# Per-head sums of squares for q and k in the attention phase: matmul shape, PSUM layout and step counts

A Trainium2 kernel in raw Bass, reviewed for correctness before it was run.

## The reference

~~~python
import numpy as np
import jax
import jax.numpy as jnp
def _softmax(x, axis=-1):
    return jax.nn.softmax(x, axis=axis)
def _gelu(x):
    return jax.nn.gelu(x, approximate=True)
def _silu(x):
    return jax.nn.silu(x)
def _sigmoid(x):
    return jax.nn.sigmoid(x)
def _layernorm(x, axis=-1, eps=1e-05):
    m = jnp.mean(x, axis=axis, keepdims=True)
    v = jnp.var(x, axis=axis, keepdims=True)
    return (x - m) / jnp.sqrt(v + eps)
def _scatter_add(tgt, idx, src, axis=0):
    return tgt.at[idx].add(src)
def _segment_sum(src, seg, n):
    return jax.ops.segment_sum(src, seg, n)
kernel_name = 'mk_prb_d1_jaxref_r8_355042'
def setup_inputs(seed: int=0):
    np.random.seed(seed)
    _w = jnp.asarray
    def _L0_attn_setup():
        import jax, jax.numpy as jnp
        import numpy as np
        from jax import lax
        B, S, HID = (4, 256, 256)
        NH, DK, DV = (32, 64, 64)
        KDIM, VDIM = (NH * DK, NH * DV)
        CONV_DIM = 2 * KDIM + VDIM
        K_CONV = 4
        EPS = 1e-06
        def _l2norm(x):
            return x * lax.rsqrt(jnp.sum(x * x, -1, keepdims=True) + EPS)
        key = jax.random.key(seed)
        ks = jax.random.split(key, 8)
        return {'hidden_states': jax.random.normal(ks[0], (B, S, HID), jnp.float32), 'w_qkvz': jax.random.normal(ks[1], (2 * KDIM + 2 * VDIM, HID), jnp.float32) * 0.02, 'w_ba': jax.random.normal(ks[2], (2 * NH, HID), jnp.float32) * 0.02, 'conv_w': jax.random.normal(ks[3], (CONV_DIM, 1, K_CONV), jnp.float32) * 0.5, 'A_log': jnp.log(jax.random.uniform(ks[4], (NH,), jnp.float32, 0.1, 16.0)), 'dt_bias': jnp.ones((NH,), jnp.float32), 'norm_weight': jnp.ones((DV,), jnp.float32), 'w_out': jax.random.normal(ks[5], (HID, VDIM), jnp.float32) * 0.02}
    _L0_attn_in = _L0_attn_setup()
    def _L0_ffn_setup():
        import jax, jax.numpy as jnp
        import numpy as np
        HIDDEN = 256
        INTER = 1024
        SCALE = 64.0
        def fwht(x):
            orig_shape = x.shape
            n = orig_shape[-1]
            x = x.reshape(-1, n)
            h = 1
            while h < n:
                x = x.reshape(-1, n // (2 * h), 2, h)
                a, b = (x[:, :, 0, :], x[:, :, 1, :])
                x = jnp.stack([a + b, a - b], axis=2).reshape(-1, n)
                h *= 2
            return (x / jnp.sqrt(jnp.asarray(n, x.dtype))).reshape(orig_shape)
        key = jax.random.key(seed)
        ks = jax.random.split(key, 8)
        inp = jax.random.normal(ks[0], (4, 256, HIDDEN), dtype=jnp.float32)
        SU_ug = jnp.where(jax.random.bernoulli(ks[1], 0.5, (HIDDEN,)), 1.0, -1.0).astype(jnp.float32)
        SU_dp = jnp.where(jax.random.bernoulli(ks[2], 0.5, (INTER,)), 1.0, -1.0).astype(jnp.float32)
        Wscale_ug = jax.random.uniform(ks[3], (2 * INTER,), jnp.float32, 0.5, 1.5)
        Wscale_dp = jax.random.uniform(ks[4], (HIDDEN,), jnp.float32, 0.5, 1.5)
        W_up = jax.random.normal(ks[5], (INTER, HIDDEN), dtype=jnp.float32) * 0.02
        W_gate = jax.random.normal(ks[6], (INTER, HIDDEN), dtype=jnp.float32) * 0.02
        W_down = jax.random.normal(ks[7], (HIDDEN, INTER), dtype=jnp.float32) * 0.02
        return {'input': inp, 'SU_ug': SU_ug, 'SU_dp': SU_dp, 'Wscale_ug': Wscale_ug, 'Wscale_dp': Wscale_dp, 'W_up': W_up, 'W_gate': W_gate, 'W_down': W_down}
    _L0_ffn_in = _L0_ffn_setup()
    _d = {'L0_attn_hidden_states': _L0_attn_in['hidden_states'], 'L0_attn_w_qkvz': _L0_attn_in['w_qkvz'], 'L0_attn_w_ba': _L0_attn_in['w_ba'], 'L0_attn_conv_w': _L0_attn_in['conv_w'], 'L0_attn_A_log': _L0_attn_in['A_log'], 'L0_attn_dt_bias': _L0_attn_in['dt_bias'], 'L0_attn_norm_weight': _L0_attn_in['norm_weight'], 'L0_attn_w_out': _L0_attn_in['w_out'], 'L0_ffn_SU_ug': _L0_ffn_in['SU_ug'], 'L0_ffn_SU_dp': _L0_ffn_in['SU_dp'], 'L0_ffn_Wscale_ug': _L0_ffn_in['Wscale_ug'], 'L0_ffn_Wscale_dp': _L0_ffn_in['Wscale_dp'], 'L0_ffn_W_up': _L0_ffn_in['W_up'], 'L0_ffn_W_gate': _L0_ffn_in['W_gate'], 'L0_ffn_W_down': _L0_ffn_in['W_down']}
    _x0 = _d['L0_attn_hidden_states']
    _d['L0_attn_hidden_states'] = jax.random.normal(jax.random.fold_in(jax.random.key(seed), 1), (4, 256, 256), dtype=_x0.dtype)
    del _x0
    return _d
def reference(L0_attn_hidden_states, L0_attn_w_qkvz, L0_attn_w_ba, L0_attn_conv_w, L0_attn_A_log, L0_attn_dt_bias, L0_attn_norm_weight, L0_attn_w_out, L0_ffn_SU_ug, L0_ffn_SU_dp, L0_ffn_Wscale_ug, L0_ffn_Wscale_dp, L0_ffn_W_up, L0_ffn_W_gate, L0_ffn_W_down):
    def _L0_attn_ref(hidden_states, w_qkvz, w_ba, conv_w, A_log, dt_bias, norm_weight, w_out):
        import jax, jax.numpy as jnp
        import numpy as np
        from jax import lax
        B, S, HID = (4, 256, 256)
        NH, DK, DV = (32, 64, 64)
        KDIM, VDIM = (NH * DK, NH * DV)
        CONV_DIM = 2 * KDIM + VDIM
        K_CONV = 4
        EPS = 1e-06
        def _l2norm(x):
            return x * lax.rsqrt(jnp.sum(x * x, -1, keepdims=True) + EPS)
        Bsz, Sl, _ = hidden_states.shape
        qkvz = (hidden_states @ w_qkvz.T).reshape(Bsz, Sl, NH, 2 * DK + 2 * DV)
        q, k, v, z = jnp.split(qkvz, [DK, 2 * DK, 2 * DK + DV], axis=-1)
        ba = (hidden_states @ w_ba.T).reshape(Bsz, Sl, NH, 2)
        b, a = (ba[..., 0], ba[..., 1])
        mixed = jnp.concatenate([q.reshape(Bsz, Sl, -1), k.reshape(Bsz, Sl, -1), v.reshape(Bsz, Sl, -1)], -1)
        mixed = jnp.swapaxes(mixed, 1, 2)
        mixed = lax.conv_general_dilated(mixed, conv_w, (1,), [(K_CONV - 1, 0)], dimension_numbers=('NCH', 'OIH', 'NCH'), feature_group_count=CONV_DIM)
        mixed = jnp.swapaxes(mixed, 1, 2)
        qf, kf, vf = jnp.split(mixed, [KDIM, 2 * KDIM], axis=-1)
        q = qf.reshape(Bsz, Sl, NH, DK)
        k = kf.reshape(Bsz, Sl, NH, DK)
        v = vf.reshape(Bsz, Sl, NH, DV)
        g = -jnp.exp(A_log) * jax.nn.softplus(a + dt_bias)
        beta = jax.nn.sigmoid(b)
        q = _l2norm(q) * DK ** (-0.5)
        k = _l2norm(k)
        qs = jnp.moveaxis(q, 1, 0)
        ks_ = jnp.moveaxis(k, 1, 0)
        vs = jnp.moveaxis(v, 1, 0)
        gs = jnp.moveaxis(g, 1, 0)
        bs = jnp.moveaxis(beta, 1, 0)
        def step(Sstate, xs):
            q_t, k_t, v_t, g_t, b_t = xs
            Sstate = Sstate * jnp.exp(g_t)[..., None, None]
            kv = jnp.einsum('bhk,bhkv->bhv', k_t, Sstate)
            delta = (v_t - kv) * b_t[..., None]
            Sstate = Sstate + k_t[..., :, None] * delta[..., None, :]
            o_t = jnp.einsum('bhk,bhkv->bhv', q_t, Sstate)
            return (Sstate, o_t)
        S0 = jnp.zeros((Bsz, NH, DK, DV), q.dtype)
        _, o = lax.scan(step, S0, (qs, ks_, vs, gs, bs))
        o = jnp.moveaxis(o, 0, 1)
        var = jnp.mean(o * o, -1, keepdims=True)
        o = o * lax.rsqrt(var + EPS) * norm_weight * jax.nn.sigmoid(z)
        return o.reshape(Bsz, Sl, VDIM) @ w_out.T
    def _L0_ffn_ref(input, SU_ug, SU_dp, Wscale_ug, Wscale_dp, W_up, W_gate, W_down):
        import jax, jax.numpy as jnp
        import numpy as np
        HIDDEN = 256
        INTER = 1024
        SCALE = 64.0
        def fwht(x):
            orig_shape = x.shape
            n = orig_shape[-1]
            x = x.reshape(-1, n)
            h = 1
            while h < n:
                x = x.reshape(-1, n // (2 * h), 2, h)
                a, b = (x[:, :, 0, :], x[:, :, 1, :])
                x = jnp.stack([a + b, a - b], axis=2).reshape(-1, n)
                h *= 2
            return (x / jnp.sqrt(jnp.asarray(n, x.dtype))).reshape(orig_shape)
        n = SU_ug.shape[0]
        x = input.reshape(-1, n)
        x = fwht(x * SU_ug) / SCALE
        x_up = x @ W_up.T * (Wscale_ug[:INTER] * SCALE)
        x_gate = x @ W_gate.T * (Wscale_ug[INTER:] * SCALE)
        x = jax.nn.silu(x_gate) * x_up
        x = fwht(x * SU_dp) / SCALE
        x = x @ W_down.T * (Wscale_dp * SCALE)
        return x.reshape(input.shape)
    x = L0_attn_hidden_states
    xn = _layernorm(x, axis=-1)
    x = x + _L0_attn_ref(xn, L0_attn_w_qkvz, L0_attn_w_ba, L0_attn_conv_w, L0_attn_A_log, L0_attn_dt_bias, L0_attn_norm_weight, L0_attn_w_out) + _L0_ffn_ref(xn, L0_ffn_SU_ug, L0_ffn_SU_dp, L0_ffn_Wscale_ug, L0_ffn_Wscale_dp, L0_ffn_W_up, L0_ffn_W_gate, L0_ffn_W_down)
    return x
_drawn_inputs = setup_inputs
def setup_inputs(seed=0):
    import zlib
    import numpy as np
    out = dict(_drawn_inputs(seed))
    spreads = {'L0_attn_dt_bias': (1.0, 0.6), 'L0_attn_norm_weight': (1.0, 0.6)}
    factors = {'L0_ffn_Wscale_ug': 4.227,
     'L0_ffn_Wscale_dp': 5.881,
     'L0_attn_w_ba': 8.0,
     'L0_attn_A_log': 3.889}
    for name, (base, spread) in spreads.items():
        noise = np.random.default_rng([zlib.crc32(name.encode()), seed]).standard_normal(out[name].shape)
        drawn = base * np.exp(spread * noise) if base else spread * noise
        out[name] = jnp.asarray(drawn.astype(out[name].dtype))
    for name, factor in factors.items():
        out[name] = (out[name] * factor).astype(out[name].dtype)
    return out
~~~

## The kernel before

This version passed the check below.

Parts that the change does not touch are left out, as marked.

~~~python
from contextlib import ExitStack
import numpy as np
import concourse.bass as bass
from concourse import mybir
from concourse.alu_op_type import AluOpType as ALU
F32 = mybir.dt.float32
BF16 = mybir.dt.bfloat16
ACT = mybir.ActivationFunctionType
AX = mybir.AxisListType
P = 128
B, S, HID = 4, 256, 256
NH, D = 32, 64
NTOK = B * S
KC = HID // P
PAIRS = NH // 2
C = 64
NCH = S // C
UNITS = B * NCH
TT = NTOK // P
INTER = 1024
IT = INTER // P
BASE = 16
EPS = 1e-6
LN_EPS = 1e-5
GATE_FLOOR = -104.0
CONST = {}
_at = 0
for _name, _n in (("ident", P), ("eye", C), ("cum", C), ("strict_bd", P), ("cum_bd", P), ("swap", P),
                  ("neg", C), ("hsel", 2), ("base", C), ("base_d", C), ("merge", C), ("diag", BASE),
                  ("tinit", BASE), ("sel", BASE * P), ("had", P), ("half", UNITS), ("neghalf", UNITS)):
    CONST[_name] = (_at, _at + _n)
    _at += _n
NCONST = _at
def constants():
    c = np.zeros((P, NCONST), np.float32)
    def put(name, x):
        c[:, CONST[name][0]:CONST[name][1]] = x
    r, i = np.arange(P)[:, None], np.arange(C)[None, :]
    cc = np.arange(P)[None, :]
    j = r % C
    put("ident", r == cc)
    put("eye", j == i)
    put("cum", j <= i)
    put("strict_bd", (r // C == cc // C) & (r % C > cc % C))
    put("cum_bd", (r // C == cc // C) & (r % C <= cc % C))
    put("swap", r // C != cc // C)
    put("neg", np.where(j > i, -1e30, 0.0))
    put("hsel", r // C == np.arange(2)[None, :])
    same = j // BASE == i // BASE
    put("base", same & (j < i))
    put("base_d", same)
    put("merge", (j // (2 * BASE) == i // (2 * BASE)) & (j // BASE < i // BASE))
    m = np.arange(BASE)[None, :]
    put("diag", r % BASE == m)
    put("tinit", np.where(r % BASE == m, np.where(m == 0, 1.0, -1.0), 0.0))
    put("sel", np.concatenate([(r // BASE == cc // BASE) & (r % BASE == row) for row in range(BASE)], axis=1))
    bits = np.array([[bin(a & b).count("1") % 2 for b in range(P)] for a in range(P)])
    put("had", 1.0 - 2.0 * bits)
    put("half", 0.5)
    put("neghalf", -0.5)
    return c
def build(nc, x, wqkvz, wba, conv, alog, dtb, nw, wout, su_ug, su_dp, ws_up, ws_gate, ws_dp,
          wup, wgate, wdown, consts, out):
    with ExitStack() as keep:
        def sb(name, shape, dt=F32, ctx=keep):
            return ctx.enter_context(nc.sbuf_tensor(name, [P] + shape, dt))
        def sem(name):
            return keep.enter_context(nc.semaphore(name))
        bank = [keep.enter_context(nc.psum_tensor(f"bank{i}", [P, 512], F32)) for i in range(8)]
        cst = sb("cst", [NCONST])
        def k(name):
            return cst[:, CONST[name][0]:CONST[name][1]]
        xnT = sb("xnT", [KC, NTOK])
        scal = sb("scal", [PAIRS, 4, UNITS])
        negb = sb("negb", [C], BF16)
        identb = sb("identb", [P], BF16)
        yacc = sb("yacc", [TT, HID])
        setup_and_ffn(nc, sem, sb, bank, k, cst, xnT, scal, negb, identb, yacc,
# ... lines 79 to 82 left out
def setup_and_ffn(nc, sem, sb, bank, k, cst, xnT, scal, negb, identb, yacc,
                  x, wba, alog, dtb, su_ug, su_dp, ws_up, ws_gate, ws_dp,
                  wup, wgate, wdown, consts):
    with ExitStack() as ctx:
# ... lines 87 to 116 left out
        with nc.Block() as block:
            @block.sync
            def _(sp):
# ... lines 120 to 123 left out
                for h in range(2):
                    rows = slice(h * C, h * C + C)
                    for m, src in enumerate((alog, dtb)):
                        sp.dma_start(ah[rows, m, :], src[1 - h:2 - h, :].broadcast_to([C, PAIRS])).then_inc(gate_in, 16)
                sp.dma_start(wdT[:, 0, :, :], wdown).then_inc(ffn_in, 16)
                for v, src in ((su, su_ug), (sd, su_dp), (wsu, ws_up), (wsg, ws_gate)):
# ... lines 130 to 133 left out
            NFFN = 16 * 8
            @block.vector
            def _(dve):
# ... lines 137 to 143 left out
                dve.wait_ge(x_in, 32)
                step(nc.vector.tensor_reduce(st[:, 0, :], xs[:], AX.X, ALU.add))
                step(nc.vector.tensor_scalar(st[:, 1, :], st[:, 0, :], 1.0 / HID, None, ALU.mult))
                step(nc.vector.tensor_tensor(xc[:], xs[:], over(st[:, 1, :], HID), ALU.subtract))
                step(nc.vector.tensor_tensor(xq[:], xc[:], xc[:], ALU.mult))
                step(nc.vector.tensor_reduce(st[:, 2, :], xq[:], AX.X, ALU.add))
                step(nc.vector.tensor_scalar(st[:, 0, :], st[:, 2, :], 1.0 / HID, LN_EPS, ALU.mult, ALU.add))
                steps["var"] = count[0]
                dve.wait_ge(rstd_done, 1)
                step(nc.vector.tensor_tensor(xs[:], xc[:], over(st[:, 3, :], HID), ALU.mult))
                steps["xn"] = count[0]
                dve.wait_ge(const_in, 16)
                step(nc.vector.tensor_copy(negb[:], k("neg")))
                step(nc.vector.tensor_copy(identb[:], k("ident")))
                for q in range(1, 4, 2):
# ... lines 159 to 222 left out
            @block.gpsimd
            def _(pool):
                pool.wait_ge(const_in, 16)
                pool.wait_ge(v_step, steps["var"])
                nc.gpsimd.tensor_tensor(st[:, 3, :], st[:, 0, :], k("neghalf")[:, 0:TT], ALU.pow).then_inc(rstd_done, 1)
            @block.scalar
# ... lines 229 to 256 left out
            def _(pe):
# ... lines 258 to 281 left out
                for m in range(4):
                    nc.tensor.matmul(bank[4 + m][:], k("had"), wdT[:, 0, 2 * m:2 * m + 2, :], start=True, stop=True).then_inc(wd_ready, 1)
                pe.wait_ge(wd_used, 4)
                pe.wait_ge(v_step, steps["g"])
                nc.tensor.matmul(bank[5][:, 0:256], k("cum_bd"), ga[:, 7, :, :], start=True, stop=True)
                nc.tensor.matmul(bank[5][:, 256:512], k("strict_bd"), ga[:, 7, :, :], start=True, stop=True).then_inc(cum_ready, 1)
                pe.wait_ge(xh_done, 4)
                for n in range(2 * IT):
# ... lines 290 to 308 left out
def attention(nc, sem, sb, bank, k, xnT, scal, negb, identb, yacc, wqkvz, conv, wout, nw):
    with ExitStack() as ctx:
# ... lines 311 to 313 left out
        SW = S + C
        NB = BASE
# ... lines 316 to 320 left out
        AT = tmp("AT", [2, B, NCH, C])
        ME = tmp("ME", [2, B, NCH, C])
        X = tmp("X", [UNITS, NB])
# ... lines 324 to 326 left out
        R = tmp("R", [2, 2, UNITS, C])
# ... lines 328 to 338 left out
        XT = tmp("XT", [UNITS, NB])
        Tb = tmp("Tb", [UNITS, NB])
        prod = tmp("prod", [UNITS, NB])
        UT = tmp("UT", [B, 2, NCH, C])
        ET = tmp("ET", [2, NCH, C])
        EH = tmp("EH", [2, NCH, C // 2])
        LA = tmp("LA", [2, UNITS, C])
# ... lines 346 to 363 left out
        DG, GR, TR = bank[2], bank[3], bank[4]
        XY, Z = [bank[5], bank[6]], bank[7]
# ... lines 366 to 369 left out
        NBLK = 2 * (P // NB)
# ... lines 371 to 377 left out
        NLOAD = len(loads)
        def slot(h, c):
            return (c - 1) % NCH if h == 0 else c
        def cols(h, w):
            a = (w + (h == 0)) * C
            return slice(a, a + C)
# ... lines 384 to 398 left out
        def steps(do, kinds, n, q):
# ... lines 400 to 453 left out
            one("M.state.0")
            one("A.at.2")
            one("M.delta.1")
            one("A.val.2")
# ... lines 458 to 464 left out
            one("M.state.2")
            one("A.at.3")
            one("M.turn.0")
            one("M.delta.3")
# ... lines 469 to 493 left out
        with nc.Block() as block:
            @block.sync
            def _(sp):
                def load(m, q):
# ... lines 498 to 504 left out
                    wait(sp, lb_done, m * 6 * B)
                    sl = slice(m, m + 1) if isinstance(m, int) else bass.ds(m, 1)
                    sp.dma_start(sc[:, q], scal[:, sl].rearrange("p o k u -> p (o k) u")).then_inc(sc_in, 16)
                for h in range(2):
# ... lines 509 to 511 left out
            def _(pe):
                def alone():
                    pe.sem_inc(turn, 1)
                def proj(m, q, i):
# ... lines 516 to 532 left out
                def turned(m, b, which, done):
                    for w in range(NCH):
                        last = nc.tensor.transpose(TR[:, w * P:w * P + P], kq[:, which, b, w * C:w * C + P], k("ident"))
                    last.then_inc(done, 1)
                def gate(m, q, b):
                    g = m * B + b
                    pe.wait_ge(gm_done, g + 1)
                    wait(pe, gexp_done, g)
                    nc.tensor.matmul(DG[:, 0:W4], k("strict_bd"), gm[:, b % 2], start=True, stop=False)
                    nc.tensor.matmul(DG[:, 0:W4], identb[:], each(negb[:]), start=False, stop=True)
                    nc.tensor.matmul(DG[:, W4:2 * W4], k("swap"), gm[:, b % 2], start=True, stop=True).then_inc(dg_done, 1)
                    pe.wait_ge(wrap_done, m * 2 + b // 2 + 1)
                    if b % 2 == 0:
                        pe.wait_ge(qs_done, m * 2 + b // 2 + 1)
                    else:
                        pe.wait_ge(v_done, 2 * g)
                    turned(m, b, 0, trk_done)
                def gram(m, q, b):
                    g = m * B + b
                    pe.wait_ge(wrap_done, m * 2 + b // 2 + 1)
                    wait(pe, pt_done, 2 * g)
                    alone()
                    for w in range(NCH):
                        for h in range(2):
                            last = nc.tensor.matmul(GR[tok[h], w * P:w * P + P], kq[dk[h], 0, b, cols(h, w)], kq[dk[h], 0:2, b, cols(h, w)],
                                                    start=True, stop=True)
                    last.then_inc(gram_done, 1)
                def val(m, q, b):
                    pe.wait_ge(kc_done, 2 * (m * B + b) + 2)
                    turned(m, b, 2, trv_done)
                def ksq(m, q, j):
                    pe.wait_ge(sqq_done, m * 2 + j + 1)
                    if j == 0:
                        wait(pe, xt_done, m)
                    else:
                        pe.wait_ge(v_done, (m * 2 + 1) * B)
                    for r in range(2):
                        for w in range(NCH):
                            nc.tensor.matmul(TR[:, 2 * (r * NCH + w):2 * (r * NCH + w) + 2], sqq[:, 0, r, w * C:w * C + P], k("hsel"), start=True, stop=True)
                        for t in range(2):
                            at = 4 * NCH + 2 * (2 * r + t)
                            last = nc.tensor.matmul(TR[:, at:at + 2], sqq[:, 1, r, t * P:t * P + P], k("hsel"), start=True, stop=True)
                    last.then_inc(qst_done, 1)
                def xt(m, q):
                    pe.wait_ge(x_done, m * B + B)
                    pe.wait_ge(v_done, (m + 1) * 2 * B)
                    for z in range(2):
                        last = nc.tensor.transpose(TR[:, z * P:z * P + P], X[:, z * 8:z * 8 + 8, :].rearrange("p u c -> p (u c)"), k("ident"))
                    last.then_inc(xt_ready, 1)
                def sel(m, q, g):
                    if g == 0:
                        pe.wait_ge(xt_done, m + 1)
                        pe.wait_ge(z_done, (m + 1) * 2)
                    if g >= 2:
                        pe.wait_ge(base_step, m * 2 * (NB - 1) + 2 * loads[g - 2][-1][0] - 1)
                    for i, at in loads[g]:
                        last = nc.tensor.matmul(ring[g % 2][:, at:at + NBLK * (i + 1)], k("sel")[:, i * P:i * P + P], XT[:, :, 0:i + 1],
                                                start=True, stop=True)
                    last.then_inc(sel_ready, 1)
                def t16(n, q):
                    pe.wait_ge(base_step, (n + 1) * 2 * (NB - 1))
                    pe.wait_ge(on_done, n * 2 + 1)
                    for z in range(2):
                        last = nc.tensor.transpose(Z[:, z * P:z * P + P], Tb[:, z * 8:z * 8 + 8, :].rearrange("p u c -> p (u c)"), k("ident"))
                    last.then_inc(t16_ready, 1)
                def u(n, q, b):
                    pe.wait_ge(tx_done, n * B + b + 1)
                    if b >= 2:
                        pe.wait_ge(u16_done, n * B + b - 1)
                    elif b == 0:
                        pe.wait_ge(acc_done, n * 4 + 1)
                    alone()
                    for w in range(NCH):
                        for h in range(2):
                            last = nc.tensor.matmul(XY[b % 2][tok[h], w * C:w * C + C], UT[tok[h], b, 1, w, :], k("eye")[tok[h]], start=True, stop=True)
                    last.then_inc(u16_ready, 1)
                def ea(n, q, b):
# ... lines 610 to 612 left out
                    else:
                        pe.wait_ge(tx_done, n * B + B)
                    alone()
                    for w in range(NCH):
                        for h in range(2):
                            last = nc.tensor.matmul(Z[tok[h], w * C:w * C + C], ME[tok[h], q, b, w, :], UT[tok[h], b, 1, w, :], start=True, stop=True)
                    last.then_inc(et_ready, 1)
                def eb(n, q, b):
# ... lines 621 to 623 left out
                    else:
                        pe.wait_ge(up_done, n * B + b - 1)
                    alone()
                    for w in range(NCH):
                        for h in range(2):
                            nc.tensor.matmul(XY[b % 2][tok[h], w * C:w * C + C], ET[tok[h], b % 2, w, :], UT[tok[h], b, 0, w, :], start=True, stop=True)
                            last = nc.tensor.matmul(XY[b % 2][tok[h], W4 + w * C:W4 + w * C + C], UT[tok[h], b, 0, w, :], ET[tok[h], b % 2, w, :],
                                                    start=True, stop=True)
                    last.then_inc(up_ready, 1)
                def ha(n, q, b):
# ... lines 634 to 636 left out
                    else:
                        pe.wait_ge(et_done, n * B + B)
                    alone()
                    for w in range(NCH):
                        for h in range(2):
                            last = nc.tensor.matmul(Z[low[h], w * H2:w * H2 + H2], AT[top[h], q, b, w, H2:C], UT[top[h], b, 1, w, 0:H2], start=True, stop=True)
                    last.then_inc(eh_ready, 1)
                def hb(n, q, b):
# ... lines 645 to 647 left out
                    else:
                        pe.wait_ge(la_done, 2 * (n * B + b - 1))
                    alone()
                    for w in range(NCH):
                        for h in range(2):
                            last = nc.tensor.matmul(XY[b % 2][top[h], w * H2:w * H2 + H2], EH[low[h], b % 2, w, :], UT[low[h], b, 0, w, H2:C],
                                                    start=True, stop=True)
                    last.then_inc(hb_ready, 1)
                def w(n, q, b):
# ... lines 657 to 660 left out
                    else:
                        pe.wait_ge(eh_done, n * B + B)
                    alone()
                    for v in range(NCH):
                        for h in range(2):
                            last = nc.tensor.matmul(Z[dk[h], v * C:v * C + C], kg[tok[h], q, b, v, :], LA[tok[h], h, b * NCH + v, :], start=True, stop=True)
                    last.then_inc(w_ready, 1)
                def delta(n, q, c):
# ... lines 669 to 675 left out
                    for b in range(B):
                        for h in range(2):
                            v = b * NCH + slot(h, c)
                            last = nc.tensor.matmul(XY[0][tok[h], b * C:b * C + C], LA[:, h, v, :], R[:, q, h, v, :], start=True, stop=True)
                    last.then_inc(dl_ready, 1)
                def state(n, q, c):
# ... lines 682 to 684 left out
                    if c < NCH - 1:
                        for b in range(B):
                            for h in range(2):
                                v = b * NCH + slot(h, c)
                                last = nc.tensor.matmul(XY[1][dk[h], b * C:b * C + C], LBs[:, q, h, v, :], R[:, q, h, v, :], start=True, stop=True)
                        last.then_inc(st_ready, 1)
                    if c == 2:
# ... lines 692 to 708 left out
                def out(n, q, t):
# ... lines 710 to 715 left out
                    for j in range(2):
                        for b in range(2 * j, 2 * j + 2):
                            last = nc.tensor.matmul(XY[1 - j][:, (b % 2) * HID:(b % 2) * HID + HID], oTs[:, t, b, :], wo[:, q, :], start=True, stop=True)
                        last.then_inc(op_ready, 1)
                pe.wait_ge(s0_zero, 1)
# ... lines 721 to 723 left out
            def _(act):
# ... lines 725 to 739 left out
                def gate(m, q, b):
# ... lines 741 to 745 left out
                    for h in range(2):
                        nc.scalar.activation(kc_[tok[h], b % 2], w4(TR[:])[tok[h], :, h * C:h * C + C], ACT.Copy).then_inc(kc_done, 1)
                def ksq(m, q, j):
                    act.wait_ge(wrap_done, m * 2 + j + 1)
                    wait(act, qst_done, m * 2 + j)
                    nc.scalar.activation(sqq[:], kq[:, 0:2, 2 * j:2 * j + 2, :], ACT.Square).then_inc(sqq_done, 1)
                def xt(m, q):
                    act.wait_ge(xt_ready, m + 1)
                    nc.scalar.activation(XT[:], w4(TR[:, 0:UNITS * NB], UNITS), ACT.Copy).then_inc(xt_done, 1)
                def u(n, q, b):
                    act.wait_ge(u16_ready, n * B + b + 1)
# ... lines 757 to 762 left out
                def ha(n, q, b):
                    act.wait_ge(up_done, n * B + b + 1)
                    for h in range(2):
                        nc.scalar.activation(LA[tok[h], h, us(b), :], UT[tok[h], b, 0], ACT.Copy).then_inc(lc_done, 1)
                    act.wait_ge(eh_ready, n * B + b + 1)
                    if b >= 2:
                        act.wait_ge(hb_ready, n * B + b - 1)
                    nc.scalar.activation(EH[:, b % 2], w4(Z[:, 0:NCH * H2]), ACT.Copy).then_inc(eh_done, 1)
                def w(n, q, b):
                    act.wait_ge(w_ready, n * B + b + 1)
                    for h in range(2):
                        nc.scalar.activation(LA[dk[h], h, us(b), :], w4(Z[dk[h], 0:W4]), ACT.Copy, scale=-1.0).then_inc(w_done, 1)
                def delta(n, q, c):
                    act.wait_ge(dl_ready, n * NCH + c + 1)
                    dst = R[tok[0], q, 0].rearrange("p (b c) d -> p b c d", b=B)[:, :, slot(0, c), :]
                    nc.scalar.activation(dst, w4(XY[0][tok[0], 0:W4]), ACT.Copy).then_inc(dl_done, 1)
                def state(n, q, c):
                    if c < NCH - 1:
                        act.wait_ge(st_ready, n * (NCH - 1) + c + 1)
                        dst = R[dk[0], q, 0].rearrange("p (b c) d -> p b c d", b=B)[:, :, slot(0, c + 1), :]
                        nc.scalar.activation(dst, w4(XY[1][dk[0], 0:W4]), ACT.Copy).then_inc(st_done, 1)
                def norm(n, q, t):
                    act.wait_ge(o_ready, n * NCH + 2 * t + 2)
                    if t:
                        act.wait_ge(ms_step, n * 2 + 1)
                    nc.scalar.activation(sqo[:], Z[:].rearrange("p (b d) -> p b d", d=D), ACT.Square).then_inc(osq_done, 1)
                def turn_(n, q, t):
                    act.wait_ge(ogT_ready, n * 2 + t + 1)
                    nc.scalar.activation(oTs[:, t], w4(XY[0][:], B), ACT.Copy).then_inc(ogT_done, 1)
                act.wait_ge(nw_in, 32)
                nc.scalar.activation(nwh[:], nwh[:], ACT.Copy, scale=0.5).then_inc(nwh_done, 1)
                act.wait_ge(nwh_done, 1)
                program(act, {"proj": proj, "gate": gate, "ksq": ksq, "xt": xt, "u": u, "ea": ea, "ha": ha, "w": w,
                              "delta": delta, "state": state, "norm": norm, "turn": turn_})
            @block.gpsimd
            def _(pool):
                def alone():
                    pool.sem_inc(pool_turn, 1)
                def wrap(m, q, j):
                    pool.wait_ge(conv_step, m * 18 + 9 * (j + 1))
                    rows = slice(2 * j, 2 * j + 2)
                    alone()
                    nc.gpsimd.tensor_copy(kq[:, :, rows, S:SW], kq[:, :, rows, 0:C]).then_inc(wrap_done, 1)
                def gate(m, q, b):
                    g = m * B + b
                    if b == 0:
                        pool.wait_ge(sc_in, (m + 1) * 16)
                    wait(pool, dg_done, g - 1)
                    nc.gpsimd.tensor_tensor(gm[:, b % 2], over(sc[:, q, 0, us(b)]), each(k("cum")), ALU.mult).then_inc(gm_done, 1)
                def ksq(m, q, j):
                    pool.wait_ge(scale_step, 5 * (m * 2 + j) + 2)
                    wait(pool, v_done, 4 * (m * 2 + j) - 4)
                    rows = slice(2 * j * NCH, (2 * j + 2) * NCH)
                    nc.gpsimd.tensor_tensor(stat[:, 2, rows], stat[:, 5, rows], k("half")[:, rows], ALU.pow).then_inc(root_done, 1)
                def gram(m, q, b):
                    g = m * B + b
                    pool.wait_ge(gexp_done, g + 1)
                    pool.wait_ge(scale_step, 5 * (m * 2 + b // 2) + 4)
                    wait(pool, pt_done, 2 * (g - 1))
                    nc.gpsimd.tensor_tensor(gb_[:, b % 2], gg[:, b % 2, 0], over(stat[:, 3, us(b)]), ALU.mult).then_inc(gb_done, 1)
                    pool.wait_ge(kc_done, 2 * g + 2)
                    nc.gpsimd.tensor_tensor(kg[:, q, b], kc_[:, b % 2], over(sc[:, q, 2, us(b)]), ALU.mult).then_inc(kg_done, 1)
                def val(m, q, b):
                    g = m * B + b
                    pool.wait_ge(at_done, g + 1)
                    wait(pool, x_done, g - 1)
                    nc.gpsimd.tensor_tensor(Xt[:, b % 2, :, 0:C // NB, :], AT[:, q, b].rearrange("p u (k c) -> p u k c", c=NB),
                                            each(k("base")).rearrange("p u (k c) -> p u k c", c=NB), ALU.mult).then_inc(x_prod, 1)
                    nc.gpsimd.tensor_tensor(ME[:, q, b], AT[:, q, b], each(k("merge")), ALU.mult).then_inc(me_done, 1)
                    pool.wait_ge(me_done, g + 1)
                    pool.wait_ge(scale_step, 5 * (m * 2 + b // 2) + 5)
                    for half in range(2):
                        hq, hk = (0, 1) if half == 0 else (1, 0)
                        if half:
                            pool.wait_ge(lb_done, 6 * g + 3)
                        nc.gpsimd.tensor_tensor(LBo[dk[hq], q, hq, us(b), :], w4(kq[dk[hq], 1, b, (1 - hq) * C:(1 - hq) * C + S]),
                                                gg[dk[hq], b % 2, 1], ALU.mult).then_inc(lb_done, 1)
                        nc.gpsimd.tensor_tensor(LBs[dk[hq], q, hq, us(b), :], each(k("eye")[dk[hq]]),
                                                gg[dk[hq], b % 2, 1, :, C - 1:C].broadcast_to([C, NCH, C]), ALU.mult).then_inc(lb_done, 1)
                        nc.gpsimd.tensor_tensor(LBs[tok[hk], q, hk, us(b), :], kc_[tok[hk], b % 2], over(stat[tok[hk], 4, us(b)]), ALU.mult)\
                          .then_inc(lb_done, 1)
                    pool.wait_ge(lb_done, 6 * g + 6)
                def xt(m, q):
                    wait(pool, t16_ready, m)
                    alone()
                    nc.gpsimd.tensor_copy(Tb[:], each(k("tinit"), UNITS)).then_inc(tinit_done, 1)
                def norm(n, q, t):
                    pool.wait_ge(ms_done, n * 2 + t + 1)
                    nc.gpsimd.tensor_tensor(ost[:, 2, :], ost[:, 1, :], k("neghalf")[:, 0:B * 2], ALU.pow).then_inc(rms_done, 1)
                nc.gpsimd.memset(R[:], 0.0).then_inc(s0_zero, 1)
                for j in range(2):
                    nc.gpsimd.tensor_copy(Xt[:, j, :, C // NB, :], each(k("diag"))).then_inc(s0_zero, 1)
                program(pool, {"wrap": wrap, "ksq": ksq, "gate": gate, "gram": gram, "val": val, "xt": xt, "norm": norm})
            @block.vector
            def _(dve):
                def proj(m, q, i):
                    if i >= 6:
                        return
                    y = kq[:, i % 3, 2 * (i // 3):2 * (i // 3) + 2, :]
                    p = w4(ring[i % 2][:], 2)
                    dve.wait_ge(tap0_done, m * 6 + i + 1)
                    for t in (1, 2, 3):
                        nc.vector.scalar_tensor_tensor(out=y[:, :, t:S], in0=p[:, :, 0:S - t], scalar=cw[:, q, i % 3, 3 - t:4 - t],
                                                       in1=y[:, :, t:S], op0=ALU.mult, op1=ALU.add).then_inc(conv_step, 1)
                        dve.wait_ge(conv_step, m * 18 + 3 * i + t)
                def ksq(m, q, j):
                    base = 5 * (m * 2 + j)
                    rows = slice(2 * j * NCH, (2 * j + 2) * NCH)
                    dve.wait_ge(qst_done, m * 2 + j + 1)
                    wait(dve, lb_done, 6 * (m * B + 2 * j - 2))
                    for h in range(2):
                        nc.vector.tensor_scalar(stat[tok[h], 5, rows], TR[tok[h], h:4 * NCH:2], EPS, None, ALU.add).then_inc(scale_step, 1)
                    nc.vector.tensor_scalar(qs[:, q, 4 * j:4 * j + 4], TR[:, 4 * NCH:4 * NCH + 8].rearrange("p (t h) -> p t h", h=2),
                                            EPS, EPS * D, ALU.add, ALU.mult).then_inc(qs_done, 1)
                    dve.wait_ge(scale_step, base + 2)
                    nc.vector.reciprocal(stat[:, 1, rows], stat[:, 5, rows]).then_inc(scale_step, 1)
                    dve.wait_ge(scale_step, base + 3)
                    if j == 0:
                        dve.wait_ge(sc_in, (m + 1) * 16)
                    nc.vector.tensor_tensor(stat[:, 3, rows], stat[:, 1, rows], sc[:, q, 1, rows], ALU.mult).then_inc(scale_step, 1)
                    dve.wait_ge(scale_step, base + 4)
                    nc.vector.tensor_tensor(stat[:, 4, rows], stat[:, 3, rows], sc[:, q, 3, rows], ALU.mult).then_inc(scale_step, 1)
                def at(m, q, b):
                    g = m * B + b
                    gr = GR[:].rearrange("p (u k c) -> p u k c", u=NCH, k=2)
                    dve.wait_ge(gram_done, g + 1)
                    dve.wait_ge(gb_done, g + 1)
                    nc.vector.tensor_tensor(AT[:, q, b], gr[:, :, 0, :], gb_[:, b % 2], ALU.mult).then_inc(at_done, 1)
                    for h in range(2):
                        nc.vector.tensor_tensor(LBo[tok[h], q, h, us(b), :], gr[tok[h], :, 1, :], gb_[tok[h], b % 2], ALU.mult).then_inc(pt_done, 1)
                def val(m, q, b):
                    g = m * B + b
                    dve.wait_ge(trv_done, g + 1)
                    dve.wait_ge(root_done, m * 2 + b // 2 + 1)
                    for h in range(2):
                        nc.vector.tensor_tensor(R[tok[h], q, h, us(b), :], w4(TR[:])[tok[h], :, h * C:h * C + C], over(stat[tok[h], 2, us(b)]),
                                                ALU.mult).then_inc(v_done, 1)
                def x(m, q, b):
                    dve.wait_ge(x_prod, m * B + b + 1)
                    if b == 0:
                        wait(dve, xt_ready, m)
                    nc.vector.tensor_reduce(X[:, us(b), :], Xt[:, b % 2].rearrange("p u k c -> p u c k"), AX.X, ALU.add).then_inc(x_done, 1)
                def sel(m, q, g):
                    if g == 0:
                        dve.wait_ge(tinit_done, m + 1)
                    dve.wait_ge(sel_ready, m * NLOAD + g + 1)
                    for i, at in loads[g]:
                        base = m * 2 * (NB - 1) + 2 * (i - 1)
                        if i > 1:
                            dve.wait_ge(base_step, base)
                        nc.vector.tensor_tensor(prod[:, :, 0:i + 1], w4(ring[g % 2][:, at:at + NBLK * (i + 1)], NBLK), Tb[:, :, 0:i + 1], ALU.mult)\
                          .then_inc(base_step, 1)
                        dve.wait_ge(base_step, base + 1)
                        nc.vector.tensor_reduce(Tb[:, :, i], prod[:, :, 0:i + 1], AX.X, ALU.add, negate=True).then_inc(base_step, 1)
                def t16(n, q):
                    dve.wait_ge(t16_ready, n + 1)
                    for b in range(B):
                        src = w4(Z[:, b * NCH * NB:(b + 1) * NCH * NB]).unsqueeze(2).broadcast_to([P, NCH, C // NB, NB])
                        nc.vector.tensor_tensor(UT[:, b, 1].rearrange("p u (k c) -> p u k c", c=NB), src,
                                                each(k("base_d")).rearrange("p u (k c) -> p u k c", c=NB), ALU.mult).then_inc(tx_done, 1)
                def eb(n, q, b):
                    dve.wait_ge(up_ready, n * B + b + 1)
                    nc.vector.tensor_tensor(UT[:, b], UT[:, b], XY[b % 2][:].rearrange("p (k u c) -> p k u c", k=2, u=NCH), ALU.subtract).then_inc(up_done, 1)
                def hb(n, q, b):
                    dve.wait_ge(hb_ready, n * B + b + 1)
                    dve.wait_ge(lc_done, 2 * (n * B + b) + 2)
                    for h in range(2):
                        nc.vector.tensor_scalar(LA[top[h], h, us(b), H2:C], w4(XY[b % 2][top[h], 0:NCH * H2]), -1.0, None, ALU.mult).then_inc(la_done, 1)
                def delta(n, q, c):
                    dve.wait_ge(dl_ready, n * NCH + c + 1)
                    dst = R[tok[1], q, 1].rearrange("p (b c) d -> p b c d", b=B)[:, :, slot(1, c), :]
                    nc.vector.tensor_copy(dst, w4(XY[0][tok[1], 0:W4])).then_inc(dl_done, 1)
                def state(n, q, c):
                    if c < NCH - 1:
                        dve.wait_ge(st_ready, n * (NCH - 1) + c + 1)
                        dst = R[dk[1], q, 1].rearrange("p (b c) d -> p b c d", b=B)[:, :, slot(1, c + 1), :]
                        nc.vector.tensor_copy(dst, w4(XY[1][dk[1], 0:W4])).then_inc(st_done, 1)
                def norm(n, q, t):
                    dve.wait_ge(osq_done, n * 2 + t + 1)
                    nc.vector.tensor_reduce(ost[:, 0, :], sqo[:], AX.X, ALU.add).then_inc(ms_step, 1)
                    dve.wait_ge(ms_step, n * 2 + t + 1)
                    h2 = lambda a: a.rearrange("p (b h) -> p b h", h=2)
                    nc.vector.scalar_tensor_tensor(out=h2(ost[:, 1, :]), in0=h2(ost[:, 0, :]), scalar=1.0 / D,
                                                   in1=qs[:, q].rearrange("p (b t) h -> p b t h", t=2)[:, :, t, :], op0=ALU.mult, op1=ALU.add).then_inc(ms_done, 1)
                def gated(n, q, t):
                    dve.wait_ge(rms_done, n * 2 + t + 1)
# ... lines 949 to 953 left out
                    nc.vector.scalar_tensor_tensor(out=og[:], in0=zt[:, q].rearrange("p (b t) m -> p b t m", t=2)[:, :, t, :], scalar=1.0, in1=og[:],
                                                   op0=ALU.add, op1=ALU.mult).then_inc(og_done, 1)
                def out(n, q, t):
                    for j in range(2):
                        dve.wait_ge(op_ready, n * 4 + 2 * t + j + 1)
                        y = yacc[:].rearrange("p (b t) m -> p b t m", t=2)[:, 2 * j:2 * j + 2, t, :]
                        nc.vector.tensor_tensor(y, y, w4(XY[1 - j][:], 2), ALU.add).then_inc(acc_done, 1)
                dve.wait_ge(s0_zero, 3)
                dve.sem_inc(on_done, 1)
                dve.sem_inc(acc_done, 1)
                program(dve, {"proj": proj, "ksq": ksq, "at": at, "val": val, "x": x, "sel": sel, "t16": t16, "eb": eb, "hb": hb,
                              "delta": delta, "state": state, "norm": norm, "gated": gated, "out": out})
def finish(nc, sem, yacc, out):
# ... lines 967 to 972 left out
def kernel(L0_attn_hidden_states, L0_attn_w_qkvz, L0_attn_w_ba, L0_attn_conv_w, L0_attn_A_log, L0_attn_dt_bias,
# ... lines 974 to 977 left out
    def lay(a):
        return np.ascontiguousarray(a)
    a = np.asarray
    w = a(L0_attn_w_qkvz).reshape(PAIRS, 2, 4, D, KC, P)[:, :, [1, 0, 2, 3]].transpose(0, 5, 4, 2, 1, 3).reshape(PAIRS, P, KC, 4, P)
    ba = a(L0_attn_w_ba).reshape(PAIRS, 2, 2, KC, P)[:, ::-1].transpose(4, 3, 1, 2, 0).reshape(P, KC, 2, 2 * PAIRS)
# ... lines 983 to 998 left out
    args = [nc.dram_tensor(f"{n}_dram", v.shape, mybir.dt.from_np(v.dtype), kind="ExternalInput").ap() for n, v in arrays.items()]
    out = nc.dram_tensor("out_dram", (NTOK, HID), F32, kind="ExternalOutput").ap()
# ... lines 1001 to 1004 left out
~~~

## The change

The squared norms of k and q were computed with full-height matmuls against a two-column head selector, which produced both heads for every token although k needed only one per half. The new version contracts each head's 64 partitions against a single column of ones and writes each result straight to the partitions and column where it is used. The k sums then form one dense block, so the vector engine adds epsilon in one instruction instead of two. The `scale_step` protocol shrinks from five increments per half-batch to four.

~~~diff
--- before.py
+++ after.py
@@ -25,9 +25,9 @@
 GATE_FLOOR = -104.0
 CONST = {}
 _at = 0
 for _name, _n in (("ident", P), ("eye", C), ("cum", C), ("strict_bd", P), ("cum_bd", P), ("swap", P),
-                  ("neg", C), ("hsel", 2), ("base", C), ("base_d", C), ("merge", C), ("diag", BASE),
+                  ("neg", C), ("one", 1), ("base", C), ("base_d", C), ("merge", C), ("diag", BASE),
                   ("tinit", BASE), ("sel", BASE * P), ("had", P), ("half", UNITS), ("neghalf", UNITS)):
     CONST[_name] = (_at, _at + _n)
     _at += _n
 NCONST = _at
@@ -44,9 +44,9 @@
     put("strict_bd", (r // C == cc // C) & (r % C > cc % C))
     put("cum_bd", (r // C == cc // C) & (r % C <= cc % C))
     put("swap", r // C != cc // C)
     put("neg", np.where(j > i, -1e30, 0.0))
-    put("hsel", r // C == np.arange(2)[None, :])
+    put("one", 1.0)
     same = j // BASE == i // BASE
     put("base", same & (j < i))
     put("base_d", same)
     put("merge", (j // (2 * BASE) == i // (2 * BASE)) & (j // BASE < i // BASE))
@@ -565,14 +565,17 @@
                     if j == 0:
                         wait(pe, xt_done, m)
                     else:
                         pe.wait_ge(v_done, (m * 2 + 1) * B)
+                    alone()
                     for r in range(2):
                         for w in range(NCH):
-                            nc.tensor.matmul(TR[:, 2 * (r * NCH + w):2 * (r * NCH + w) + 2], sqq[:, 0, r, w * C:w * C + P], k("hsel"), start=True, stop=True)
-                        for t in range(2):
-                            at = 4 * NCH + 2 * (2 * r + t)
-                            last = nc.tensor.matmul(TR[:, at:at + 2], sqq[:, 1, r, t * P:t * P + P], k("hsel"), start=True, stop=True)
+                            for h in range(2):
+                                at = r * NCH + w
+                                nc.tensor.matmul(TR[tok[h], at:at + 1], sqq[dk[h], 0, r, cols(h, w)], k("one")[dk[h]], start=True, stop=True)
+                                at = 2 * NCH + 2 * (2 * r + w // 2) + h
+                                rows = slice(w % 2 * C, w % 2 * C + C)
+                                last = nc.tensor.matmul(TR[rows, at:at + 1], sqq[dk[h], 1, r, w * C:w * C + C], k("one")[dk[h]], start=True, stop=True)
                     last.then_inc(qst_done, 1)
                 def xt(m, q):
                     pe.wait_ge(x_done, m * B + B)
                     pe.wait_ge(v_done, (m + 1) * 2 * B)
@@ -809,16 +812,16 @@
                         pool.wait_ge(sc_in, (m + 1) * 16)
                     wait(pool, dg_done, g - 1)
                     nc.gpsimd.tensor_tensor(gm[:, b % 2], over(sc[:, q, 0, us(b)]), each(k("cum")), ALU.mult).then_inc(gm_done, 1)
                 def ksq(m, q, j):
-                    pool.wait_ge(scale_step, 5 * (m * 2 + j) + 2)
+                    pool.wait_ge(scale_step, 4 * (m * 2 + j) + 1)
                     wait(pool, v_done, 4 * (m * 2 + j) - 4)
                     rows = slice(2 * j * NCH, (2 * j + 2) * NCH)
                     nc.gpsimd.tensor_tensor(stat[:, 2, rows], stat[:, 5, rows], k("half")[:, rows], ALU.pow).then_inc(root_done, 1)
                 def gram(m, q, b):
                     g = m * B + b
                     pool.wait_ge(gexp_done, g + 1)
-                    pool.wait_ge(scale_step, 5 * (m * 2 + b // 2) + 4)
+                    pool.wait_ge(scale_step, 4 * (m * 2 + b // 2) + 3)
                     wait(pool, pt_done, 2 * (g - 1))
                     nc.gpsimd.tensor_tensor(gb_[:, b % 2], gg[:, b % 2, 0], over(stat[:, 3, us(b)]), ALU.mult).then_inc(gb_done, 1)
                     pool.wait_ge(kc_done, 2 * g + 2)
                     nc.gpsimd.tensor_tensor(kg[:, q, b], kc_[:, b % 2], over(sc[:, q, 2, us(b)]), ALU.mult).then_inc(kg_done, 1)
@@ -829,9 +832,9 @@
                     nc.gpsimd.tensor_tensor(Xt[:, b % 2, :, 0:C // NB, :], AT[:, q, b].rearrange("p u (k c) -> p u k c", c=NB),
                                             each(k("base")).rearrange("p u (k c) -> p u k c", c=NB), ALU.mult).then_inc(x_prod, 1)
                     nc.gpsimd.tensor_tensor(ME[:, q, b], AT[:, q, b], each(k("merge")), ALU.mult).then_inc(me_done, 1)
                     pool.wait_ge(me_done, g + 1)
-                    pool.wait_ge(scale_step, 5 * (m * 2 + b // 2) + 5)
+                    pool.wait_ge(scale_step, 4 * (m * 2 + b // 2) + 4)
                     for half in range(2):
                         hq, hk = (0, 1) if half == 0 else (1, 0)
                         if half:
                             pool.wait_ge(lb_done, 6 * g + 3)
@@ -865,23 +868,22 @@
                         nc.vector.scalar_tensor_tensor(out=y[:, :, t:S], in0=p[:, :, 0:S - t], scalar=cw[:, q, i % 3, 3 - t:4 - t],
                                                        in1=y[:, :, t:S], op0=ALU.mult, op1=ALU.add).then_inc(conv_step, 1)
                         dve.wait_ge(conv_step, m * 18 + 3 * i + t)
                 def ksq(m, q, j):
-                    base = 5 * (m * 2 + j)
+                    base = 4 * (m * 2 + j)
                     rows = slice(2 * j * NCH, (2 * j + 2) * NCH)
                     dve.wait_ge(qst_done, m * 2 + j + 1)
                     wait(dve, lb_done, 6 * (m * B + 2 * j - 2))
-                    for h in range(2):
-                        nc.vector.tensor_scalar(stat[tok[h], 5, rows], TR[tok[h], h:4 * NCH:2], EPS, None, ALU.add).then_inc(scale_step, 1)
-                    nc.vector.tensor_scalar(qs[:, q, 4 * j:4 * j + 4], TR[:, 4 * NCH:4 * NCH + 8].rearrange("p (t h) -> p t h", h=2),
+                    nc.vector.tensor_scalar(stat[:, 5, rows], TR[:, 0:2 * NCH], EPS, None, ALU.add).then_inc(scale_step, 1)
+                    nc.vector.tensor_scalar(qs[:, q, 4 * j:4 * j + 4], TR[:, 2 * NCH:2 * NCH + 8].rearrange("p (t h) -> p t h", h=2),
                                             EPS, EPS * D, ALU.add, ALU.mult).then_inc(qs_done, 1)
+                    dve.wait_ge(scale_step, base + 1)
+                    nc.vector.reciprocal(stat[:, 1, rows], stat[:, 5, rows]).then_inc(scale_step, 1)
                     dve.wait_ge(scale_step, base + 2)
-                    nc.vector.reciprocal(stat[:, 1, rows], stat[:, 5, rows]).then_inc(scale_step, 1)
-                    dve.wait_ge(scale_step, base + 3)
                     if j == 0:
                         dve.wait_ge(sc_in, (m + 1) * 16)
                     nc.vector.tensor_tensor(stat[:, 3, rows], stat[:, 1, rows], sc[:, q, 1, rows], ALU.mult).then_inc(scale_step, 1)
-                    dve.wait_ge(scale_step, base + 4)
+                    dve.wait_ge(scale_step, base + 3)
                     nc.vector.tensor_tensor(stat[:, 4, rows], stat[:, 3, rows], sc[:, q, 3, rows], ALU.mult).then_inc(scale_step, 1)
                 def at(m, q, b):
                     g = m * B + b
                     gr = GR[:].rearrange("p (u k c) -> p u k c", u=NCH, k=2)
~~~

## The check

The check is the build for the chip, then a run in the instruction-level simulator with its race detector on. The run must end, and the outputs must be finite and agree with the reference within bounds. The ways it can end:

A. it passes
B. a data race: two accesses to the same memory (SBUF, PSUM or DRAM) that nothing orders, a PSUM bank conflict among them
C. a semaphore race: a wait that different increments can meet, or an increment or clear that is not ordered with a wait and can change what the wait sees
D. deadlock or hang: instructions wait on each other for ever, whether the build finds the cycle, the simulator stops, or the run times out
E. NaN or inf turns up in an output or on the way
F. wrong values: finite, but they differ from the reference by more than the check allows
G. a read of memory that was never written or still holds another tile's data, or an access out of bounds
H. the build refuses the kernel: no space, an operand or instruction that the hardware rules do not allow, or a check of the builder such as low-precision accumulation
I. the chip stops the program with an error

## The review, before the run

**PE writes into `TR` (least trusted).** The old `ksq` contracted all 128 partitions. The new one contracts `sqq[dk[h], ...]`, so each matmul occupies a 64-row tile. The omitted definitions can be recovered from `cols`, `hsel` and the use of `LA`: `dk[0]`=0:64, `tok[0]`=64:128, `dk[1]`=64:128, `tok[1]`=0:64.

For r=0, w=0 the issue order is:
- k, h=0: rows 0:64 to `TR[64:128, 0]`
- q, h=0: rows 0:64 to `TR[0:64, 8]`
- k, h=1: rows 64:128 to `TR[0:64, 0]`
- q, h=1: rows 64:128 to `TR[0:64, 9]`

The second and third come from different row tiles and land in the same bank and the same two quadrants. At w=1 `rows` is 64:128. The q matmul for h=1 (row tile 64) then writes quadrants 2 and 3, and the next matmul, k for w=2, h=0 (row tile 0), writes the same quadrants. No wait stands between any of these.

The Trainium skill, "PSUM — Partial Sum Buffer", says that different row tiles may not access one bank at the same time and that software must order them. It reports an error for wider outputs and silently wrong sums at one or two columns. "TensorE: Matmul & The Clock Gate" says that matmuls in distinct row groups run concurrently, starting about 4 ns apart. Disjoint columns do not help, because the conflict is per bank and quadrant.

The other row-tiled bursts shown (`gram`, `u`, `ea`, `eb`, `ha`, `hb`, `w`) tie each output partition range to one row tile, for example `GR[tok[h]]` from `kq[dk[h]]`. The k half of the new code keeps that pairing. The q half breaks it, because `rows` depends on `w` and not on `h`.

`alone()` runs once before the burst, so it cannot separate matmuls inside it. The remaining doubt is whether the detector models row-tile overlap within one engine or treats PE order as enough.

**Layout.** k column `r * NCH + w` matches the unit offset in `stat[:, 5, rows]`. `cols(0, 3)` is 256:320, inside the wrapped width SW=320. q column `8 + 2*(2r + w//2) + h` with partitions `w%2*C` matches the `(t h)` view of `TR[:, 8:16]`. All 16 columns on 128 partitions are written before they are read.

**`scale_step`.** The increments per (m, j) are now `stat` 5, 1, 3 and 4, four in all. DVE waits at base+1, +2 and +3. Pool waits at +1 for `stat` 5, +3 for `stat` 3 and +4 for `stat` 4. All match over 32 half-batches. No other user of the semaphore is visible.

**Reuse of `TR`.** PE still waits for `xt_done` or `v_done` before the burst. `qst_done` is on the last matmul. `qs_done` follows both DVE reads and holds back the next `turned` for even b. This is safe.

**`sqq`.** ACT's `Square` waits for `qst_done` from the previous half, and PE waits for `sqq_done`. This is safe.

**`stat` 5 reuse.** DVE waited for `root_done` in `val` before it reaches the next pair, so Pool's read of the old values is over.

**Written bits.** Every matmul has `start=True, stop=True` and nothing accumulates. Clearing the bits leaves data in other columns intact.

**Constants.** `one` is one column where `hsel` had two, so later constants shift by one fp32. They stay element-aligned, and sizes and offsets come from one table. No remaining `hsel` use is visible.

**Build and numerics.** `[64,64]` by `[64,1]` fp32 operands at starts 0 and 64 are legal, and both tile pairings already occur in `gram` and `ea`. The old selector only added zero products, so the sums are equivalent.

Chances: A 39%, B 47%, C 2%, D 2%, E 1%, F 4%, G 1%, H 3%, I 1%.

Forecast: B

## The result

The version failed with a data race.

~~~text
PsumBankConflict: PSUM bank conflict (core 0): PE WRITE(bank4) and the earlier PE WRITE(bank4) both use PSUM bank 4, partitions 0-31, and nothing orders them: the earlier instruction is PE instruction #230 and engine PE is only synchronized with PE instructions through #228. PSUM collision: two Tensor Engine matmuls from different row tiles (stationary operands at SBUF partitions 0 and 64, tiling mode 64x64) write the same PSUM bank quadrant (partitions 0-63 and 0-63) without ordering. The PE array runs different row tiles of one tiling mode concurrently; on trn2 this is NRT error 1004 (PSUM_COLLISION) at 4 or more fp32 columns per matmul and silently wrong sums at 1-2 columns. Order the two with a semaphore wait, or put them on different banks. (neuron-cc's scheduler fences such pairs, in a pass concourse does not run; Tile serializes the accesses to each PSUM bank.)
Prior Instruction I-716 :  PE Matmult out=[dt.float32@bank4_set+8:[[512, 64], [1, 1]]] in=[dt.float32@cst_set+704:[[3137, 64], [1, 1]], dt.float32@sqq_set+640:[[1280, 64], [1, 64]]] start_tensor_calc=True stop_tensor_calc=True tile_size=(64, 64) tile_position=(0, 0) 
Current Instruction I-717 :  PE Matmult out=[dt.float32@bank4_set:[[512, 64], [1, 1]]] in=[dt.float32@cst_set+201472:[[3137, 64], [1, 1]], dt.float32@sqq_set+81920:[[1280, 64], [1, 64]]] start_tensor_calc=True stop_tensor_calc=True tile_size=(64, 64) tile_position=(64, 0) 
~~~

## The repair

A later version passed the same check. Against the failing version:

~~~diff
--- before.py
+++ after.py
@@ -20,19 +20,19 @@
 INTER = 1024
 IT = INTER // P
 BASE = 16
 EPS = 1e-6
 LN_EPS = 1e-5
 GATE_FLOOR = -104.0
 CONST = {}
 _at = 0
 for _name, _n in (("ident", P), ("eye", C), ("cum", C), ("strict_bd", P), ("cum_bd", P), ("swap", P),
-                  ("neg", C), ("one", 1), ("base", C), ("base_d", C), ("merge", C), ("diag", BASE),
+                  ("neg", C), ("one", 1), ("hsel", 2), ("base", C), ("base_d", C), ("merge", C), ("diag", BASE),
                   ("tinit", BASE), ("sel", BASE * P), ("had", P), ("half", UNITS), ("neghalf", UNITS)):
     CONST[_name] = (_at, _at + _n)
     _at += _n
 NCONST = _at
 def constants():
     c = np.zeros((P, NCONST), np.float32)
     def put(name, x):
         c[:, CONST[name][0]:CONST[name][1]] = x
     r, i = np.arange(P)[:, None], np.arange(C)[None, :]
@@ -40,18 +40,19 @@
     j = r % C
     put("ident", r == cc)
     put("eye", j == i)
     put("cum", j <= i)
     put("strict_bd", (r // C == cc // C) & (r % C > cc % C))
     put("cum_bd", (r // C == cc // C) & (r % C <= cc % C))
     put("swap", r // C != cc // C)
     put("neg", np.where(j > i, -1e30, 0.0))
     put("one", 1.0)
+    put("hsel", r // C == np.arange(2)[None, :])
     same = j // BASE == i // BASE
     put("base", same & (j < i))
     put("base_d", same)
     put("merge", (j // (2 * BASE) == i // (2 * BASE)) & (j // BASE < i // BASE))
     m = np.arange(BASE)[None, :]
     put("diag", r % BASE == m)
     put("tinit", np.where(r % BASE == m, np.where(m == 0, 1.0, -1.0), 0.0))
     put("sel", np.concatenate([(r // BASE == cc // BASE) & (r % BASE == row) for row in range(BASE)], axis=1))
     bits = np.array([[bin(a & b).count("1") % 2 for b in range(P)] for a in range(P)])
@@ -566,21 +567,21 @@
                         wait(pe, xt_done, m)
                     else:
                         pe.wait_ge(v_done, (m * 2 + 1) * B)
                     alone()
                     for r in range(2):
                         for w in range(NCH):
                             for h in range(2):
                                 at = r * NCH + w
                                 nc.tensor.matmul(TR[tok[h], at:at + 1], sqq[dk[h], 0, r, cols(h, w)], k("one")[dk[h]], start=True, stop=True)
-                                at = 2 * NCH + 2 * (2 * r + w // 2) + h
-                                rows = slice(w % 2 * C, w % 2 * C + C)
-                                last = nc.tensor.matmul(TR[rows, at:at + 1], sqq[dk[h], 1, r, w * C:w * C + C], k("one")[dk[h]], start=True, stop=True)
+                    for t in range(4):
+                        at = 2 * NCH + 2 * t
+                        last = nc.tensor.matmul(TR[:, at:at + 2], sqq[:, 1, t // 2, (t % 2) * P:(t % 2) * P + P], k("hsel"), start=True, stop=True)
                     last.then_inc(qst_done, 1)
                 def xt(m, q):
                     pe.wait_ge(x_done, m * B + B)
                     pe.wait_ge(v_done, (m + 1) * 2 * B)
                     for z in range(2):
                         last = nc.tensor.transpose(TR[:, z * P:z * P + P], X[:, z * 8:z * 8 + 8, :].rearrange("p u c -> p (u c)"), k("ident"))
                     last.then_inc(xt_ready, 1)
                 def sel(m, q, g):
                     if g == 0:
~~~

## Which parts matter

Each of these was run through the same check:

- only the part of the repair at lines 29 to 29 (from `("neg", C), ("one", 1), ("base", C), ("base_d", C), ("merge", C), ("di`) of the failing version: failed with a data race, as before
- the repair without its part at lines 49 to 49 (from `same = j // BASE == i // BASE`) of the failing version: gave wrong values ("output 0 (4, 256, 256): relative error 6.441e-02 (under 2e-2 is asked for); farthest at (3, 0, 34): -0.5522235631942749 for 1.1164309978485107")
- the repair without its part at lines 575 to 577 (from `at = 2 * NCH + 2 * (2 * r + w // 2) + h`) of the failing version: failed with a data race, as before

## Why

The fault is in the tensor engine's `ksq`. Inside `for h in range(2)` it issues two matmuls that both contract `sqq[dk[h], ...]`, so `h` fixes the row tile. The k matmul writes `TR[tok[h], at:at + 1]`, so each output half belongs to one row tile. The q matmul writes `TR[rows, at:at + 1]` with `rows = slice(w % 2 * C, w % 2 * C + C)`. That depends on `w` and not on `h`, so both row tiles write the same partitions.

The tool's two operands can be counted out for `r = 0`, `w = 0`:

- I-716 writes `bank4_set+8`, partitions 0 to 63. It reads `sqq_set+640`, and 640 is 2 × 320, the start of index 1 (q) of `sqq`. This is q for `h = 0`, with `at` = 2·4 + 0 = 8, at `tile_position=(0, 0)`.
- I-717 writes `bank4_set`, column 0, partitions 0 to 63. It reads `sqq_set+81920`, which is 64 × 1280, so it starts at partition 64. This is k for `h = 1`, with `at` = 0, at `tile_position=(64, 0)`.
- The constant offsets agree. `one` begins at 704, and 64 × 3137 + 704 = 201472.

These are the second and third matmuls of the burst. They use different columns but the same bank and the same two quadrants. The Trainium skill, "PSUM — Partial Sum Buffer", says row tiles may not access one bank at the same time and that software must order them. Nothing does: `alone()` comes once before the loops, and `last.then_inc(qst_done, 1)` comes after the final matmul. The tool reports that PE is synchronized only through #228, while the earlier write is #230.

The fault recurs later in the burst. At `w = 1`, q for `h = 1` (row tile 64) writes partitions 64 to 127, and the next matmul, k for `h = 0` at `w = 2` (row tile 0), writes the same partitions.

The q sums need both heads for every token, so tying `rows` to `h` as for k would lose results. The repair therefore returns q to full-height matmuls, `TR[:, at:at + 2]` from `sqq[:, 1, ...]` against the two-column `hsel`. One matmul now contracts all 128 partitions and yields both heads. In `ksq` only the k matmuls remain row-tiled, and each of their output halves belongs to one row tile.

The runs of parts decide which lines matter:

- The table entry for `hsel` alone still races.
- The repair without its change to the q matmuls still races, so that change removes the fault.
- Without `put("hsel", ...)` the race is gone but the relative error is 6.441e-02. `constants()` starts from `np.zeros`, so the selector would be zero and the q sums would be zero.

The two constant lines are therefore support for the new matmuls and do nothing for the race. The q change without the table entry was not run; `k("hsel")` would then find no entry in `CONST`.

This is a cure, since the conflicting row-tiled writes no longer exist. The repair leaves the k half, `alone()`, the dense column layout and the four-step `scale_step` counts as they were. With the row-tiled q matmuls gone, all of these pass the check.

The evidence does not show whether other orderings, such as semaphore waits between the conflicting matmuls or a separate bank for each row tile, would pass here (not run).

## On a chip

Yes, very likely. The PSUM skill page reports that two matmul writes from different row tiles into one bank and quadrant give silently wrong sums at 1 or 2 columns, and the tool message says the same. These outputs are one column wide, so the norms of q or k could be wrong with no error raised; no chip run of this kernel is shown.

## The review in hindsight

The review chose the right letter and named the exact pair. The step that decided it was writing out the issue order for r=0, w=0 and finding that "The second and third come from different row tiles and land in the same bank and the same two quadrants." The tool's two instructions are those two. It recovered `dk` and `tok` from their uses, and the tile positions in the message agree for the matmuls concerned.

It also saw why the k half is safe, in "the q half breaks it, because `rows` depends on `w` and not on `h`", and that one `alone()` cannot separate matmuls inside the burst. Its clearances of the layout and the `scale_step` counts are consistent with the repair, which keeps both and passes.

The one weakness is the 39% left on A. It rested on doubt about what the detector models and not on any line of code that orders the two writes.

## What to carry to other kernels

When a full-height matmul is split into 64-row pieces, list for each piece its row tile (the operand's start partition) and its output bank and quadrants, in issue order. Within an unordered burst, check that no bank and quadrant receives writes from two different row tiles of one tiling mode; disjoint columns do not help. If one output range needs sums from both halves of the partitions, a full-height matmul with a selector operand is the form that passed the check here. A wait before the burst and an increment after it order nothing inside it.
